# A change to a kernel

A Trainium2 kernel in raw Bass. Each change is traced through the code before it is run; then its result is given, and at the end why.

## The inputs

From the reference program:

~~~python
kernel_name = 'mk_lm_tower_d1_tok_ids256_r4_ca94a4'
~~~

The reference program's inputs, by name, type and shape:

~~~text
x: int32 [2, 1024]
L0_tok_embedding: float32 [32000, 64]
L0_tok_gates: float32 [32000]
L0_attn_ln_g: float32 [64]
L0_attn_ln_b: float32 [64]
L0_attn_w1: float32 [64, 64]
L0_attn_b1: float32 [64]
L0_attn_w2: float32 [64, 64]
L0_attn_b2: float32 [64]
L0_attn_w3: float32 [64, 64]
L0_attn_b3: float32 [64]
L0_attn_down_w: float32 [64, 128]
L0_attn_down_b: float32 [64]
L0_attn_hconv_w: float32 [64, 64, 3]
L0_attn_hconv_b: float32 [64]
L0_attn_f_inproj: float32 [2, 256, 64]
L0_attn_f_convw: float32 [2, 128, 4]
L0_attn_f_convb: float32 [2, 128]
L0_attn_f_xproj: float32 [2, 36, 128]
L0_attn_f_dtw: float32 [2, 128, 4]
L0_attn_f_dtb: float32 [2, 128]
L0_attn_f_Alog: float32 [2, 128, 16]
L0_attn_f_D: float32 [2, 128]
L0_attn_f_outw: float32 [2, 64, 128]
L0_attn_f_rms: float32 [2, 64]
L0_attn_b_inproj: float32 [2, 256, 64]
L0_attn_b_convw: float32 [2, 128, 4]
L0_attn_b_convb: float32 [2, 128]
L0_attn_b_xproj: float32 [2, 36, 128]
L0_attn_b_dtw: float32 [2, 128, 4]
L0_attn_b_dtb: float32 [2, 128]
L0_attn_b_Alog: float32 [2, 128, 16]
L0_attn_b_D: float32 [2, 128]
L0_attn_b_outw: float32 [2, 64, 128]
L0_attn_b_rms: float32 [2, 64]
L0_ffn_gate_w: float32 [64, 64]
L0_ffn_lattice_weights: float32 [64, 64, 64]
L0_ffn_out_w: float32 [64, 64]
L0_ffn_out_b: float32 [64]
L0_ffn_ln_g: float32 [64]
L0_ffn_ln_b: float32 [64]
~~~

## The kernel

This version passes the check below. Parts that the changes do not touch are left out, as marked.

~~~python
from contextlib import ExitStack
import concourse.bass as bass
from concourse import mybir
F32 = mybir.dt.float32
F32R = mybir.dt.float32r
I32 = mybir.dt.int32
U32 = mybir.dt.uint32
ALU = mybir.AluOpType
ACT = mybir.ActivationFunctionType
AX_X = mybir.AxisListType.X
P = 128
V, D = 32000, 64
NB, T = 2, 1024
J = T // P
NC = NB * J
HALF = NC // 2 * D
DI, NS, TAPS, RANK = 128, 16, 4, 4
GR = P // NS
NG = DI // GR
H = 512
BLOCKS = 4
STEPS = 2 * NG
E, TOPK = 64, 6
ES, DS = 16, 8
NE, ND = E // ES, D // DS
# ... lines 26 to 30 left out
WX, WZ, CW, XB, XC, X4, DTW = 0, 128, 256, 512, 640, 768, 896
RMS, CONVB, DTB, WPACK = 1024, 1025, 1026, 1027
RES = NG + 1
IDN, SUM, ONE, IOTA, CEPS, C1, CPACK = 0, 128, 256, 384, 448, 449, 450
SEL, SELE, SPACK = 0, 1024, 1536
# ... lines 36 to 52 stand in the diff
def step_no(unit, s):
    return 2 * STEPS * unit[0] + STEPS * unit[1] + s
def unit_no(unit):
    return 2 * unit[0] + unit[1]
def prep_no(unit, kind, k=0):
    i, b = unit
    if kind == K_MS:
        if isinstance(i, int) and unit == (0, 0):
            return k + 1
        i, b = (i, 0) if b else (i - 1, 1)
    first = 0 if b else 1
    at = {K_XI: 2 * k, K_Z: 2 * k + 1, K_DT: 4, K_DP: 4 + first + k, K_MS: 6 + first + k,
          K_BC: 8 + first + k}[kind]
    if isinstance(i, int) and (i, b) == (BLOCKS - 1, 1) and kind == K_BC:
        at -= 2
    return 2 + PER_BLOCK * i + 13 * b + at + 1
def x_at(i, b):
    return (NB * (i % 2) + b) * T
def x_no(slot, b, half):
    return 4 * slot + 2 * b + half + 1
# ... lines 73 to 75 left out
    first = until(s - 1) + 1 if s > -AHEAD else 0
    return [(u, t % STEPS) for t in range(first, until(s) + 1) for u in ((cur if t < STEPS else nxt),) if u is not None]
def run_slots(loop, slot, prepare, normalise, opening, close):
# ... lines 79 to 118 left out
    rest_of_block(BLOCKS - 1, True)
def tower_kernel(nc, ids, table, wpack, outw, res, consts, spack, mpack, rows, lattice, out):
    with ExitStack() as ctx:
        def sb(name, shape, dt=F32):
            return ctx.enter_context(nc.sbuf_tensor(name, shape, dt))
        def sem(name):
            return ctx.enter_context(nc.semaphore(name))
        stack = [sb(f"stack{b}", [P, 4 * T], F32R) for b in range(NB)]
# ... lines 127 to 133 stand in the diff
        reside = sb("reside", [P, BLOCKS * RES])
        alog = sb("alog", [P, BLOCKS * NG])
        neg_a = sb("neg_a", [P, BLOCKS * NG])
        last_h = sb("last_h", [P, NG])
        a_cur, a_next = sb("a_cur", [P, NG]), sb("a_next", [P, NG])
        wraw = sb("wraw", [P, WPACK])
        out_w = sb("out_w", [P, P])
        w_xi = sb("w_xi", [P, 2 * DI])
        w_z = sb("w_z", [D, DI])
        w_dt = sb("w_dt", [P, DI])
        skip = sb("skip", [P, DI])
# ... lines 145 to 160 left out
        xs = cut(2 * NB * T)
        after_xs = place[0]
        xn2 = cut(T + 4)
        scr_a, scr_b, scr_c, scr_r = cut(T), cut(T), cut(T), cut(T)
        dl, uu = cut(T), cut(T)
        xi, sz, brep, crep = [cut(T)], [cut(T)], [cut(T)], [cut(T)]
# ... lines 167 to 171 left out
        yz = [cut(H) for _ in range(2)]
# ... lines 173 to 176 left out
        o_a, o_b = ([cut(J * D) for _ in range(NB)] for _ in range(2))
# ... lines 178 to 182 left out
        c_cat, c_feat = [cut(T) for _ in range(NB)], [cut(T) for _ in range(NB)]
        c_a, c_b, c_rest, c_weighed, c_x = ([cut(J * D) for _ in range(NB)] for _ in range(5))
        assert place[0] <= after_spare
        c_mean = [hn[:, b * J * D:(b + 1) * J * D] for b in range(NB)]
        c_gate = [x2[:, b * J * D:(b + 1) * J * D] for b in range(NB)]
# ... lines 188 to 191 left out
        x_stack, gate_stack = stack[0][:, 0:2 * T], stack[0][:, 2 * T:4 * T]
# ... lines 193 to 208 left out
        w_in, outw_in, outw_zero, shifted = sem("w_in"), sem("outw_in"), sem("outw_zero"), sem("shifted")
# ... lines 210 to 216 left out
        xl_turned, xl_kept, x1_made, x1_kept = sem("xl_turned"), sem("xl_kept"), sem("x1_made"), sem("x1_kept")
        x1_again, x1_zero, x2_made, x2_kept, conv_made = sem("x1_again"), sem("x1_zero"), sem("x2_made"), sem("x2_kept"), sem("conv_made")
        a_capped, a_exp, a_neg, a_copied, a_fetched, xn_zero = sem("a_capped"), sem("a_exp"), sem("a_neg"), sem("a_copied"), sem("a_fetched"), sem("xn_zero")
        x_ready, x_squared, r_ready = sem("x_ready"), sem("x_squared"), sem("r_ready")
        xn_ready, w_scaled, xi_ready, z_ready = sem("xn_ready"), sem("w_scaled"), sem("xi_ready"), sem("z_ready")
        prep_mm, prep_read = sem("prep_mm"), sem("prep_read")
# ... lines 223 to 226 left out
        bx_done, scan_done, hc_done, hc_summed = sem("bx_done"), sem("scan_done"), sem("hc_done"), sem("hc_summed")
        skip_made, yz_done, out_mm = sem("skip_made"), sem("yz_done"), sem("out_mm")
        cat_act, cat_dve, down_made, down_step = sem("cat_act"), sem("cat_dve"), sem("down_made"), sem("down_step")
        q_turned, q_kept, y3_made = sem("q_turned"), sem("q_kept"), sem("y3_made")
        x3_turned, x3_kept, gate_made, gate_step = sem("x3_turned"), sem("x3_kept"), sem("gate_made"), sem("gate_step")
        gate_exp, rep_made, rep_kept = sem("gate_exp"), sem("rep_made"), sem("rep_kept")
        gate_turned, gate_high, gate_low = sem("gate_turned"), sem("gate_high"), sem("gate_low")
        x3_high, x3_low = sem("x3_high"), sem("x3_low")
# ... lines 235 to 243 left out
        made = 0
# ... lines 245 to 268 left out
        SPREADS = [part for m in sorted(SPREAD_AT) for part in SPREAD_AT[m]]
        REP_BANKS = 5
        def factors(m):
            b, n = divmod(m, NZB)
            ei, di = divmod(n, ND)
            after = max(SPREADS.index((b, NE + di)), SPREADS.index((b, ei))) + 1
            return xrep[di], srep[ei], 2 * after
        def products_until(eng, m):
            if sum(k < m for k in dve_z):
# ... lines 278 to 289 stand in the diff
                    eng.wait_ge(prep_read, prep_no(last, K_Z, 1))
                ops.tensor_tensor(xn2[0:D, 3:3 + T], xs[0:D, bass.ds(x_at(i, b), T)],
# ... lines 292 to 301 stand in the diff
        @block.sync
        def _(sp):
            sp.dma_start(idx_i[:, :], ids.rearrange("b (p j) -> p b j", j=J)).then_inc(ids_in, 16)
            sp.dma_start(cst[:, :], consts).then_inc(cst_in, 16)
# ... lines 306 to 309 left out
            sp.dma_start(wraw[:, :], wpack[0:P, :]).then_inc(w_in, 16)
            sp.dma_start(out_w[:, 0:D], outw[0:P, :]).then_inc(outw_in, 16)
# ... lines 312 to 314 left out
            def stack_up(unit, which):
                for k, (part, made, moved) in enumerate(((hi, hi_made, hi_moved), (lo, lo_made, lo_moved))):
                    sp.wait_ge(made, 2 * unit_no(unit) + which + 1)
                    for side in range(2):
                        cols = slice((2 * which + side) * T, (2 * which + side + 1) * T)
# ... lines 320 to 377 left out
        def _(act):
# ... lines 379 to 396 left out
            def opening(b, k):
# ... lines 398 to 404 left out
                if k == 13:
                    for half in range(2):
                        q = 2 * b + half
                        act.wait_ge(xl_turned, q + 1)
                        nc.scalar.activation(feat_t[0:D, q * H:(q + 1) * H], bank[half][0:D, :], ACT.Identity,
                                             bias=mix[0:D, LNB:LNB + 1], scale=mix[0:D, LNG:LNG + 1]) \
                            .then_inc(xl_kept, 1)
                if k == 15:
                    x1_v = x1p[0:D, b * (T + 2) + 1:b * (T + 2) + 1 + T].rearrange("p (t j) -> p j t", j=J)
                    for half in range(2):
                        act.wait_ge(x1_made, 2 * b + half + 1)
# ... lines 416 to 421 stand in the diff
                if s == 10:
                    act.wait_ge(x_ready, x_no(i, b, 1))
                    if not isinstance(i, int) or w > 0:
# ... lines 425 to 491 stand in the diff
                    act.wait_ge(dta_ready, step_no(unit, 0))
                    nc.scalar.copy(a_cur[:, :], a_next[:, :]).then_inc(a_copied, 1)
                    act.wait_ge(a_copied, unit[0] + 1)
                elif t == 0 and unit[1] == 0:
                    act.wait_ge(a_copied, 1)
                g = group_of(t % NG)
                n = step_no(unit, t)
                act.wait_ge(da_mm, n + 1)
                if not (isinstance(n, int) and n < DTA_RING):
                    act.wait_ge(scan_done, n + 1 - DTA_RING)
                nc.scalar.activation(dta[t % DTA_RING], da_bank[t % DA_RING][:, :], ACT.Exp,
                                     scale=a_cur[:, g:g + 1]).then_inc(dta_ready, 1)
# ... lines 504 to 510 stand in the diff
                if s == 1 and cur is not None and cur[1] == 0:
                    if prev is not None:
# ... lines 513 to 519 stand in the diff
            def close(b, k):
                if k == 0:
                    act.wait_ge(x_ready, x_no(BLOCKS + 1, b, 1))
                    act.wait_ge(prep_read, prep_no((BLOCKS - 1, 1), K_BC, 3))
                    nc.scalar.copy(c_cat[b][0:D, :], xs[0:D, x_at(0, b):x_at(0, b) + T]).then_inc(cat_act, 1)
                if k == 5:
                    square(2, b, c_a[b], c_b[b])
# ... lines 527 to 553 stand in the diff
                    nc.scalar.copy(c_feat[b][:, 0:H], bank[6 + b][:, :]).then_inc(lat_kept, 1)
                if k == 6:
                    square(4, b, c_a[b], c_b[b])
# ... lines 557 to 559 left out
            for products, closing, ends in FFN_STEPS:
                for b, part in (part for m in products for part in SPREAD_AT.get(m, ())):
                    dst = srep[part] if part < NE else xrep[part - NE]
# ... lines 563 to 577 left out
        def _(dve):
# ... lines 579 to 609 left out
            def opening(b, k):
# ... lines 611 to 666 left out
                if k == 17:
# ... lines 668 to 673 left out
                    back = nc.vector.tensor_copy(xs[0:D, (NB + b) * T:(NB + b + 1) * T],
                                                 xs[0:D, b * T:(b + 1) * T][:, ::-1])
                    if b == 1:
                        back.then_inc(x_ready, 4)
            def prepare(unit, s):
                i, b = unit
                w = unit_no(unit)
                if s == 0 and b == 0:
                    dve.wait_ge(w_in, 16 * i + 16)
                    nc.vector.scalar_tensor_tensor(
                        w_xi[:, :].rearrange("p (a d) -> p a d", a=2),
                        wraw[:, WX:WX + DI].unsqueeze(1).to_broadcast([P, 2, DI]), wraw[:, RMS:RMS + 1],
                        wraw[:, CW:CW + 2 * DI].rearrange("p (a d) -> p a d", a=2), ALU.mult, ALU.mult)
                    nc.vector.tensor_scalar(w_z[:, :], wraw[0:D, WZ:WZ + DI], wraw[0:D, RMS:RMS + 1], None,
# ... lines 688 to 695 stand in the diff
                    nc.vector.tensor_tensor(lo[:, :], uu if k else dl, hi[:, :].bitcast(F32), ALU.subtract) \
                        .then_inc(lo_made, 1)
            def normalise(unit, s):
                if isinstance(unit[0], int) and unit == (0, 0):
                    pool_share_of_norm(dve, nc.vector, unit, s)
            def finish(unit, half):
                i, b = unit
                cols = slice(half * H, (half + 1) * H)
# ... lines 704 to 710 stand in the diff
                if not (isinstance(n, int) and n < H_RING):
                    dve.wait_ge(hc_done, n + 1 - H_RING)
                if half == 1:
                    initial = last_h[:, k:k + 1]
                    dve.wait_ge(last_saved, 4 * unit_no(unit) + k // 4 + 1)
# ... lines 716 to 719 left out
                nc.vector.tensor_tensor_scan(hst[t % H_RING], dta[t % DTA_RING], u_bank[t % U_RING][:, :], initial,
                                             ALU.mult, ALU.add).then_inc(scan_done, 1)
# ... lines 722 to 745 left out
            def close(b, k):
# ... lines 747 to 773 left out
                if k == 9:
                    dve.wait_ge(down_step, d0 + 4)
                    nc.vector.tensor_tensor(tiles(c_b[b]), tiles(c_a[b]), row_of(R_LNB, J), ALU.add) \
                        .then_inc(down_step, 1)
                if k == 10:
                    dve.wait_ge(down_step, d0 + 5)
                    nc.vector.tensor_tensor(c_a[b], c_b[b], x2[:, mine], ALU.mult).then_inc(down_step, 1)
                if k == 14:
                    dve.wait_ge(y3_made, b + 1)
                    nc.vector.tensor_tensor(h[:, mine], h[:, mine], p_bank[:, :], ALU.add).then_inc(down_step, 1)
                if k == 15:
                    dve.wait_ge(down_step, d0 + 7)
                    centre(n + 1, b, h[:, mine], c_x[b])
                if k == 18:
# ... lines 788 to 799 stand in the diff
                    dve.wait_ge(gate_made, b + 1)
                    nc.vector.tensor_copy(c_gate[b], p_bank[:, :]).then_inc(gate_step, 1)
                    dve.wait_ge(gate_step, g0 + 1)
                    for c in range(J):
                        last = nc.vector.max(top[:, 8 * c:8 * c + 8], c_gate[b][:, c * D:(c + 1) * D])
                    last.then_inc(top_done, 1)
                if k == 26:
                    dve.wait_ge(top_done, b + 1)
                    nc.vector.tensor_tensor(tiles(c_mean[b]), tiles(c_gate[b]),
                                            top_v[:, :, 0:1].to_broadcast([P, J, D]), ALU.subtract) \
                        .then_inc(gate_step, 1)
# ... lines 811 to 813 left out
                    for c in range(J):
                        last = nc.vector.match_replace(c_rest[b][:, c * D:(c + 1) * D], top[:, 8 * c:8 * c + 8],
                                                       c_gate[b][:, c * D:(c + 1) * D], -BIG)
                    last.then_inc(gate_step, 1)
                if k == 27:
                    dve.wait_ge(gate_step, g0 + 4)
                    nc.vector.tensor_tensor(c_b[b], c_rest[b], c_gate[b], ALU.not_equal).then_inc(gate_step, 1)
                if k == 28:
                    dve.wait_ge(gate_step, g0 + 5)
                    dve.wait_ge(gate_exp, b + 1)
                    nc.vector.tensor_tensor(c_weighed[b], c_b[b], c_mean[b], ALU.mult).then_inc(gate_step, 1)
                    dve.wait_ge(gate_step, g0 + 6)
                    nc.vector.tensor_reduce(stat_of(b, 9), tiles(c_weighed[b]), AX_X, ALU.add).then_inc(gate_step, 1)
                if k == 29:
                    dve.wait_ge(gate_step, g0 + 7)
                    nc.vector.reciprocal(stat_of(b, 10), stat_of(b, 9)).then_inc(gate_step, 1)
# ... lines 830 to 842 stand in the diff
                if k == 0:
                    nc.vector.tensor_tensor(tiles(c_x[b]), tiles(c_x[b]), row_of(R_OUTB, J), ALU.add) \
                        .then_inc(end_step, 1)
                if k == 4:
                    dve.wait_ge(end_step, e0 + 1)
                    for half, src in enumerate((bank[6 + b], bank[5])):
                        cols = slice(half * HALF // 2, (half + 1) * HALF // 2)
                        dve.wait_ge(proj_made, 2 * b + half + 1)
                        nc.vector.tensor_tensor(c_rest[b][:, cols], c_x[b][:, cols], src[:, 0:HALF // 2], ALU.add) \
# ... lines 852 to 870 left out
            for products, closing, ends in FFN_STEPS:
                for m in products:
                    if m in dve_z:
                        x, scores, after = factors(m)
# ... lines 875 to 877 left out
                        nc.vector.tensor_tensor(zring[m % ZRING], x, scores, ALU.mult).then_inc(z_dve, 1)
# ... lines 879 to 882 left out
        @block.tensor
        def _(pe):
            ident = cst[:, IDN:IDN + P]
# ... lines 886 to 903 stand in the diff
                        pe.wait_ge(x1_again, 2)
                    for half in range(2):
                        q = 2 * b + half
                        pe.wait_ge(xl_kept, q + 1)
                        nc.tensor.matmul(bank[2 + half][0:D, :], mix[0:D, W1:W1 + D], feat_t[0:D, q * H:(q + 1) * H],
# ... lines 909 to 911 left out
                    for m in range(J):
                        c = J * b + m
                        last = nc.tensor.matmul(bank[4][:, m * D:(m + 1) * D], feat_t[0:D, c * P:(c + 1) * P],
                                                mix[0:D, W2:W2 + D], start=True, stop=True)
                    last.then_inc(x2_made, 1)
                if k == 16:
# ... lines 918 to 920 left out
                    for half in range(2):
                        first = b * (T + 2) + half * H
                        nc.tensor.matmul(bank[half][0:D, :], mix[:, HCONV:HCONV + D], x1p[:, first:first + H],
                                         start=True, stop=False)
# ... lines 925 to 933 stand in the diff
                    nc.tensor.matmul(dst, lhs, rhs, start=True, stop=False)
# ... lines 935 to 982 stand in the diff
                first = (2 * which + side) * T + half * H
                return nc.tensor.matmul(dst[:, :], sel[:, SEL + g * P:SEL + (g + 1) * P],
                                        stack[unit[1]][:, first:first + H], start=True, stop=True)
            def sum_states(unit, t0):
                half, k0 = divmod(t0, NG)
# ... lines 988 to 1025 stand in the diff
                    pe.wait_ge(outw_zero, 1)
                    pe.wait_ge(x_ready, 8)
# ... lines 1028 to 1042 stand in the diff
                    if t == 0:
                        pe.wait_ge(hi_moved, 64 * unit_no(unit) + 32)
                        pe.wait_ge(lo_moved, 64 * unit_no(unit) + 32)
                    if not (isinstance(n, int) and n < DA_RING):
                        pe.wait_ge(dta_ready, n + 1 - DA_RING)
                    spread_step(unit, 0, t, da_bank[t % DA_RING]).then_inc(da_mm, 1)
                if s >= 6 and s % 4 == 2 and cur is not None:
# ... lines 1050 to 1056 stand in the diff
            def close(b, k):
                if k == 1:
                    pe.wait_ge(cat_act, b + 1)
                    pe.wait_ge(cat_dve, b + 1)
                    if b == 0:
                        pe.wait_ge(prep_read, prep_no((BLOCKS - 1, 1), K_BC, 3))
                    else:
                        pe.wait_ge(gate_low, 2)
                    cat_v = c_cat[b].rearrange("p (t j) -> p j t", j=J)
                    for m in range(J):
                        last = nc.tensor.matmul(p_bank[:, m * D:(m + 1) * D], cat_v[:, m, :],
                                                mix[:, DOWN:DOWN + D], start=True, stop=True)
# ... lines 1069 to 1097 stand in the diff
                    if b:
                        pe.wait_ge(end_step, 3)
                    for half, dst in enumerate((bank[6 + b], bank[5])):
                        r_ = slice(half * D, (half + 1) * D)
                        for m in range(4):
                            last = nc.tensor.matmul(dst[:, m * D:(m + 1) * D], c_feat[b][r_, m * P:(m + 1) * P],
                                                    mix[r_, OUTW:OUTW + D], start=True, stop=True)
                        last.then_inc(proj_made, 1)
            run_slots(pe.Fori, slot, prepare, normalise, opening, close)
            def use_product(m):
# ... lines 1108 to 1112 left out
                for half in range(2):
                    last = nc.tensor.matmul(bank[6 + b][half * D:(half + 1) * D, :], lat[:, n * D:(n + 1) * D],
# ... lines 1115 to 1217 left out
~~~

## The check

Each version is built for the chip and then run in the instruction-level simulator with its race detector on. The run must end, and the outputs must be finite and agree with the reference within bounds. A version can fail by a data race, a semaphore race, a deadlock, NaN or inf, wrong values, a read of memory that it has not written, or a refusal by the build. The simulator fills memory that was never written with NaN and refuses most reads of bytes that still belong to an earlier tile.

## Change 1, to the kernel above

~~~diff
--- before.py
+++ after.py
@@ -36,17 +36,19 @@
 W1, W2, W3, DOWN, GATEW, OUTW, HCONV = 0, 64, 128, 192, 256, 320, 384
 LNG, LNB, B1, HB, MPACK = 512, 513, 514, 515, 516
 R_B2, R_DOWNB, R_LNG, R_LNB, R_B3, R_OUTB, R_FG, R_FB = range(8)
-DA_RING, U_RING, DTA_RING, HC_RING, H_RING = 2, 3, 8, 8, 8
+DA_RING, U_RING, DTA_RING, HC_RING, H_RING = 2, 4, 8, 8, 8
+U_AHEAD = 2
 AHEAD = 4
-LEAD = {5: 1, 6: 2, 7: 2, 8: 1, 15: 1, 16: 2, 17: 2, 18: 1}
+LEAD = {7: 1, 8: 2, 9: 2, 10: 1, 16: 1, 17: 2, 18: 2, 19: 1}
 CUT = 9
-CLOSE = 7
+CLOSE = 8
 PER_BLOCK = 25
 ARENA = 34000
 ZRING = 6
 END = 12
 OPEN, OPEN_LAG = 18, 6
-OPEN_AT, OPEN_LATE = {11: 12, 15: 13, 16: 14, 18: 15}, {7: 16, 8: 17}
+OPEN_AT, OPEN_LATE = {11: 12, 15: 13, 16: 14, 18: 15}, {8: 16, 9: 17}
+BC_AT = (21, 25, 27, 29)
 K_XI, K_Z, K_DT, K_DP, K_MS, K_BC = range(6)
 def group_of(k):
     return (k % 4) * 4 + k // 4
@@ -127,7 +129,7 @@
         hi, lo = sb("hi", [P, T], F32R), sb("lo", [P, T], F32R)
         sel = sb("sel", [P, SPACK], F32R)
         bank = [ctx.enter_context(nc.psum_tensor(f"bank{i}", [P, H], F32)) for i in range(8)]
-        da_bank, u_bank, y_bank, p_bank = bank[0:2], bank[2:5], bank[5:7], bank[7]
+        da_bank, u_bank, y_bank, p_bank = bank[0:2], bank[2:6], bank[6], bank[7]
         cst = sb("cst", [P, CPACK])
         mix = sb("mix", [P, MPACK])
         row = sb("row", [P, 8 * D])
@@ -278,12 +280,10 @@
                 eng.wait_ge(z_dve, sum(k < m for k in dve_z))
             if sum(k < m for k in pool_z):
                 eng.wait_ge(z_pool, sum(k < m for k in pool_z))
-        def second_bank(b, k):
-            return bank[5] if b or k > 16 else bank[6]
         def pool_share_of_norm(eng, ops, unit, s):
             i, b = unit
             w = unit_no(unit)
-            if s == 23:
+            if s == 24:
                 eng.wait_ge(r_ready, w + 1)
                 if not isinstance(i, int) or w > 0:
                     last = (i, 0) if b else (i - 1, 1)
@@ -292,10 +292,10 @@
                                   scr_r[0:D, :], ALU.mult).then_inc(xn_ready, 1)
         def pool_share(eng, ops, unit, s):
             b, w = unit[1], unit_no(unit)
-            if s == 18:
+            if s == 20:
                 eng.wait_ge(dt_log, w + 1)
                 ops.tensor_tensor(dl, dl, scr_c, ALU.add).then_inc(dt_made, 1)
-            if s == 20:
+            if s == 22:
                 eng.wait_ge(dt_made, w + 1)
                 ops.tensor_tensor(uu, dl, xi[b], ALU.mult).then_inc(u_made, 1)
         block = ctx.enter_context(nc.Block())
@@ -416,6 +416,10 @@
                         nc.scalar.activation(x1_v[:, 4 * half:4 * half + 4, :],
                                              bank[2 + half][0:D, :].rearrange("p (j t) -> p j t", j=4),
                                              ACT.Identity, bias=mix[0:D, B1:B1 + 1]).then_inc(x1_kept, 1)
+            def log_of_mean(unit, half):
+                act.wait_ge(prep_mm, prep_no(unit, K_MS, half))
+                nc.scalar.activation(scr_r[0:D, half * H:(half + 1) * H], p_bank[0:D, :], ACT.Ln,
+                                     bias=eps[0:D, :]).then_inc(prep_read, 1)
             def normalise(unit, s):
                 i, b = unit
                 w = unit_no(unit)
@@ -425,67 +429,67 @@
                         act.wait_ge(xn_ready, w)
                     nc.scalar.activation(scr_r[0:D, :], xs[0:D, bass.ds(x_at(i, b), T)], ACT.Square) \
                         .then_inc(x_squared, 1)
-                if s == 17:
-                    for half, src in enumerate((p_bank, y_bank[1])):
-                        act.wait_ge(prep_mm, prep_no(unit, K_MS, half))
-                        nc.scalar.activation(scr_r[0:D, half * H:(half + 1) * H], src[0:D, :], ACT.Ln,
-                                             bias=eps[0:D, :]).then_inc(prep_read, 1)
+                if s == 18 and isinstance(i, int) and w == 0:
+                    log_of_mean(unit, 0)
+                    log_of_mean(unit, 1)
+                if s == 19:
                     act.wait_ge(prep_read, prep_no(unit, K_MS, 1))
                     nc.scalar.activation(scr_r[0:D, :], scr_r[0:D, :], ACT.Exp, scale=-0.5).then_inc(r_ready, 1)
             def prepare(unit, s):
                 i, b = unit
                 w = unit_no(unit)
                 later = not (isinstance(i, int) and w < 2)
-                if s == 1:
-                    act.wait_ge(prep_mm, prep_no(unit, K_XI, 0))
-                    nc.scalar.activation(xi[b][:, 0:H], p_bank[:, :], ACT.Identity,
+                if s in (1, 5):
+                    half = s // 5
+                    if half and later:
+                        act.wait_ge(yz_done, 2 * w - 2)
+                    act.wait_ge(prep_mm, prep_no(unit, K_XI, half))
+                    nc.scalar.activation(xi[b][:, half * H:(half + 1) * H], p_bank[:, :], ACT.Identity,
                                          bias=wraw[:, CONVB:CONVB + 1]).then_inc(prep_read, 1)
-                if s == 2:
-                    act.wait_ge(prep_mm, prep_no(unit, K_Z, 0))
-                    nc.scalar.copy(sz[b][:, 0:H], y_bank[0][:, :]).then_inc(prep_read, 1)
-                if s == 5:
-                    if later:
-                        act.wait_ge(yz_done, 2 * w - 2)
-                    act.wait_ge(prep_mm, prep_no(unit, K_XI, 1))
-                    nc.scalar.activation(xi[b][:, H:2 * H], p_bank[:, :], ACT.Identity,
-                                         bias=wraw[:, CONVB:CONVB + 1]).then_inc(prep_read, 1)
-                    act.wait_ge(prep_mm, prep_no(unit, K_Z, 1))
-                    nc.scalar.copy(sz[b][:, H:2 * H], y_bank[0][:, :]).then_inc(prep_read, 1)
-                if s == 7:
-                    if b == 0:
-                        act.wait_ge(prep_mm, prep_no(unit, K_DT))
-                        nc.scalar.copy(w_dt[:, :], p_bank[:, 0:DI]).then_inc(prep_read, 1)
+                if s in (3, 9):
+                    half = s // 9
+                    act.wait_ge(prep_mm, prep_no(unit, K_Z, half))
+                    nc.scalar.copy(sz[b][:, half * H:(half + 1) * H], p_bank[:, :]).then_inc(prep_read, 1)
+                if s == 9:
                     act.wait_ge(prep_read, prep_no(unit, K_Z, 1))
                     nc.scalar.activation(xi[b], xi[b], ACT.Silu).then_inc(xi_ready, 1)
                     nc.scalar.activation(sz[b], sz[b], ACT.Silu).then_inc(z_ready, 1)
-                if s == 8 and b == 0 and not isinstance(i, int):
-                    nc.scalar.copy(a_next[:, :], neg_a[:, bass.ds(i * NG, NG)]).then_inc(a_fetched, 1)
-                if s in (12, 13):
-                    half = s - 12
-                    src = (p_bank, y_bank[1])[half]
+                if s == 11 and b == 0:
+                    act.wait_ge(prep_mm, prep_no(unit, K_DT))
+                    nc.scalar.copy(w_dt[:, :], p_bank[:, 0:DI]).then_inc(prep_read, 1)
+                    if not isinstance(i, int):
+                        nc.scalar.copy(a_next[:, :], neg_a[:, bass.ds(i * NG, NG)]).then_inc(a_fetched, 1)
+                if s in (13, 15):
+                    half = (s - 13) // 2
                     act.wait_ge(prep_mm, prep_no(unit, K_DP, half))
-                    nc.scalar.activation(scr_a[:, half * H:(half + 1) * H], src[:, :], ACT.Abs,
+                    nc.scalar.activation(scr_a[:, half * H:(half + 1) * H], p_bank[:, :], ACT.Abs,
                                          bias=wraw[:, DTB:DTB + 1]).then_inc(dt_abs, 1)
-                    nc.scalar.activation(dl[:, half * H:(half + 1) * H], src[:, :], ACT.Relu,
+                    nc.scalar.activation(dl[:, half * H:(half + 1) * H], p_bank[:, :], ACT.Relu,
                                          bias=wraw[:, DTB:DTB + 1]).then_inc(prep_read, 1)
-                if s == 14:
+                if s == 16:
                     act.wait_ge(dt_abs, 2 * w + 2)
                     nc.scalar.activation(scr_b[:, :], scr_a[:, :], ACT.Exp, scale=-1.0).then_inc(dt_exp, 1)
-                if s == 17:
+                if s == 18:
+                    after = None
+                    if not (isinstance(i, int) and unit == (BLOCKS - 1, 1)):
+                        after = (i + 1, 0) if b else (i, 1)
+                        log_of_mean(after, 0)
                     act.wait_ge(dt_exp, w + 1)
                     nc.scalar.activation(scr_c[:, :], scr_b[:, :], ACT.Ln, bias=one).then_inc(dt_log, 1)
-                if s in (21, 25):
-                    k = (s - 21) // 4
+                    if after is not None:
+                        log_of_mean(after, 1)
+                if s in (23, 26):
+                    k = (s - 23) // 3
                     act.wait_ge(u_made if k else dt_made, w + 1)
                     if k or not (isinstance(i, int) and w == 0):
                         act.wait_ge(hi_moved, 64 * w + 32 * k)
                         act.wait_ge(lo_made, 2 * w + k)
                     nc.scalar.copy(hi[:, :], uu if k else dl).then_inc(hi_made, 1)
-                if s in (24, 25, 27, 28):
-                    k = (24, 25, 27, 28).index(s)
-                    dst, src = ((brep[b], p_bank), (crep[b], y_bank[0]))[k % 2]
+                if s in BC_AT:
+                    k = BC_AT.index(s)
                     act.wait_ge(prep_mm, prep_no(unit, K_BC, k))
-                    nc.scalar.copy(dst[:, k // 2 * H:(k // 2 + 1) * H], src[:, :]).then_inc(prep_read, 1)
+                    nc.scalar.copy((brep, crep)[k % 2][b][:, k // 2 * H:(k // 2 + 1) * H], p_bank[:, :]) \
+                        .then_inc(prep_read, 1)
             def factor(unit, t):
                 if t == 0 and unit[1] == 0 and not isinstance(unit[0], int):
                     act.wait_ge(a_fetched, unit[0])
@@ -504,7 +508,7 @@
             def keep_out(unit, half):
                 i, b = unit
                 act.wait_ge(out_mm, 2 * unit_no(unit) + half + 1)
-                nc.scalar.copy(xs[0:D, bass.ds(x_at(i, b) + half * H, H)], y_bank[half][0:D, :]).then_inc(x_ready, 1)
+                nc.scalar.copy(xs[0:D, bass.ds(x_at(i, b) + half * H, H)], p_bank[0:D, :]).then_inc(x_ready, 1)
             def slot(cur, prev, nxt, s):
                 for unit, t in factor_steps(cur, nxt, s):
                     factor(unit, t)
@@ -513,7 +517,7 @@
                         act.wait_ge(hc_summed, step_no(cur, 0) - 4)
                     nc.scalar.activation(skip[:, :], cst[:, IDN:IDN + P], ACT.Copy,
                                          scale=reside[:, bass.ds(cur[0] * RES + NG, 1)]).then_inc(skip_made, 1)
-                if s == 22 and cur is not None:
+                if s == 23 and cur is not None:
                     keep_out(cur, 0)
                 if s == 6 and prev is not None:
                     keep_out(prev, 1)
@@ -527,27 +531,27 @@
                 if k == 7:
                     deviation(2, b)
                 if k == 12:
-                    for half, src in enumerate((p_bank, second_bank(b, k))):
+                    for half in range(2):
                         act.wait_ge(q_turned, 2 * b + half + 1)
-                        nc.scalar.copy(c_feat[b][0:D, half * H:(half + 1) * H], src[0:D, :]).then_inc(q_kept, 1)
+                        nc.scalar.copy(c_feat[b][0:D, half * H:(half + 1) * H], p_bank[0:D, :]).then_inc(q_kept, 1)
                 if k == 17:
                     square(3, b, c_x[b], c_mean[b])
                 if k == 19:
                     deviation(3, b)
-                if k == 22:
-                    for half, src in enumerate((p_bank, second_bank(b, k))):
-                        act.wait_ge(x3_turned, 2 * b + half + 1)
-                        nc.scalar.copy(c_feat[b][0:D, half * H:(half + 1) * H], src[0:D, :]).then_inc(x3_kept, 1)
-                        cols = slice((2 * b + half) * H, (2 * b + half + 1) * H)
-                        nc.scalar.copy(x_stack[0:D, cols], src[0:D, :]).then_inc(x3_high, 1)
+                if k in (21, 22):
+                    half = k - 21
+                    act.wait_ge(x3_turned, 2 * b + half + 1)
+                    cols = slice((2 * b + half) * H, (2 * b + half + 1) * H)
+                    nc.scalar.copy(c_feat[b][0:D, half * H:(half + 1) * H], p_bank[0:D, :]).then_inc(x3_kept, 1)
+                    nc.scalar.copy(x_stack[0:D, cols], p_bank[0:D, :]).then_inc(x3_high, 1)
                 if k == 27:
                     act.wait_ge(gate_step, 9 * b + 2)
                     nc.scalar.activation(c_mean[b], c_mean[b], ACT.Exp).then_inc(gate_exp, 1)
-                if k == 31:
-                    for half, src in enumerate((p_bank, second_bank(b, k))):
-                        act.wait_ge(gate_turned, 2 * b + half + 1)
-                        cols = slice((2 * b + half) * H, (2 * b + half + 1) * H)
-                        nc.scalar.copy(gate_stack[0:D, cols], src[0:D, :]).then_inc(gate_high, 1)
+                if k in (30, 31):
+                    half = k - 30
+                    act.wait_ge(gate_turned, 2 * b + half + 1)
+                    cols = slice((2 * b + half) * H, (2 * b + half + 1) * H)
+                    nc.scalar.copy(gate_stack[0:D, cols], p_bank[0:D, :]).then_inc(gate_high, 1)
             def end(b, k):
                 if k == 1:
                     act.wait_ge(z_used, NZB * (b + 1))
@@ -688,8 +692,8 @@
                                             ALU.mult).then_inc(w_scaled, 1)
                 if isinstance(i, int) and w == 0:
                     pool_share(dve, nc.vector, unit, s)
-                if s in (22, 26):
-                    k = (s - 22) // 4
+                if s in (24, 27):
+                    k = (s - 24) // 3
                     dve.wait_ge(hi_made, 2 * w + k + 1)
                     if k or not (isinstance(i, int) and w == 0):
                         dve.wait_ge(lo_moved, 64 * w + 32 * k)
@@ -704,7 +708,7 @@
                 dve.wait_ge(hc_summed, step_no(unit, NG * (half + 1)))
                 if half == 0:
                     dve.wait_ge(z_ready, unit_no(unit) + 1)
-                nc.vector.tensor_tensor(yz[half], y_bank[half][:, :], sz[b][:, cols], ALU.mult).then_inc(yz_done, 1)
+                nc.vector.tensor_tensor(yz[half], y_bank[:, :], sz[b][:, cols], ALU.mult).then_inc(yz_done, 1)
             def scan(unit, t):
                 half, k = divmod(t, NG)
                 n = step_no(unit, t)
@@ -788,12 +792,12 @@
                     sum_squares(n + 1, b, c_mean[b])
                 if k == 20:
                     scale(n + 1, b, c_x[b], c_x[b])
-                if k == 23:
-                    for half, src in enumerate((p_bank, second_bank(b, k))):
-                        cols = slice((2 * b + half) * H, (2 * b + half + 1) * H)
-                        dve.wait_ge(x3_high, 2 * b + half + 1)
-                        nc.vector.tensor_tensor(x_stack[D:2 * D, cols], src[0:D, :], x_stack[0:D, cols].bitcast(F32),
-                                                ALU.subtract).then_inc(x3_low, 1)
+                if k in (21, 23):
+                    half = (k - 21) // 2
+                    cols = slice((2 * b + half) * H, (2 * b + half + 1) * H)
+                    dve.wait_ge(x3_high, 2 * b + half + 1)
+                    nc.vector.tensor_tensor(x_stack[D:2 * D, cols], p_bank[0:D, :], x_stack[0:D, cols].bitcast(F32),
+                                            ALU.subtract).then_inc(x3_low, 1)
                 top = top8[:, b * J * 8:(b + 1) * J * 8]
                 top_v = top.rearrange("p (c k) -> p c k", k=8)
                 if k == 25:
@@ -830,13 +834,12 @@
                     dve.wait_ge(gate_step, g0 + 8)
                     nc.vector.tensor_tensor(tiles(c_gate[b]), tiles(c_weighed[b]), of_tile(stat_of(b, 10)),
                                             ALU.mult).then_inc(gate_step, 1)
-                if k == 32:
-                    for half, src in enumerate((p_bank, second_bank(b, k))):
-                        cols = slice((2 * b + half) * H, (2 * b + half + 1) * H)
-                        dve.wait_ge(gate_high, 2 * b + half + 1)
-                        nc.vector.tensor_tensor(gate_stack[D:2 * D, cols], src[0:D, :],
-                                                gate_stack[0:D, cols].bitcast(F32), ALU.subtract) \
-                            .then_inc(gate_low, 1)
+                if k in (30, 32):
+                    half = (k - 30) // 2
+                    cols = slice((2 * b + half) * H, (2 * b + half + 1) * H)
+                    dve.wait_ge(gate_high, 2 * b + half + 1)
+                    nc.vector.tensor_tensor(gate_stack[D:2 * D, cols], p_bank[0:D, :],
+                                            gate_stack[0:D, cols].bitcast(F32), ALU.subtract).then_inc(gate_low, 1)
             def end(b, k):
                 mine = slice(b * J * D, (b + 1) * J * D)
                 e0, n = 5 * b, 4
@@ -886,18 +889,18 @@
             pe.wait_ge(cst_in, 16)
             pe.wait_ge(mix_in, 16)
             pe.wait_ge(sel_done, 1)
-            def turn_batch(src, banks, made):
-                for half, dst in enumerate(banks):
-                    for m in range(4):
-                        c = 4 * half + m
-                        last = nc.tensor.transpose(dst[0:D, m * P:(m + 1) * P], src[:, c * D:(c + 1) * D], ident)
-                    last.then_inc(made, 1)
+            def turn(src, half, dst, made):
+                for m in range(4):
+                    c = 4 * half + m
+                    last = nc.tensor.transpose(dst[0:D, m * P:(m + 1) * P], src[:, c * D:(c + 1) * D], ident)
+                last.then_inc(made, 1)
             def opening(b, k):
                 if k == 12:
                     pe.wait_ge(ln_step[b], 10)
                     if b:
                         pe.wait_ge(x_ready, 2)
-                    turn_batch(o_b[b], bank[0:2], xl_turned)
+                    for half in range(2):
+                        turn(o_b[b], half, bank[half], xl_turned)
                 if k == 14:
                     if b:
                         pe.wait_ge(x1_kept, 2)
@@ -925,9 +928,9 @@
                         nc.tensor.matmul(bank[half][0:D, :], mix[0:D, HCONV + D:HCONV + 2 * D],
                                          x1p[0:D, first + 2:first + 2 + H], start=False, stop=True) \
                             .then_inc(conv_made, 1)
-            def product(n, dst, lhs, rhs, more=None, back=2):
-                if not (isinstance(n, int) and n <= back):
-                    pe.wait_ge(prep_read, n - back)
+            def product(n, dst, lhs, rhs, more=None):
+                if not (isinstance(n, int) and n == 1):
+                    pe.wait_ge(prep_read, n - 1)
                 if more is None:
                     nc.tensor.matmul(dst, lhs, rhs, start=True, stop=True).then_inc(prep_mm, 1)
                 else:
@@ -935,48 +938,46 @@
                     nc.tensor.matmul(dst, more[0], more[1], start=False, stop=True).then_inc(prep_mm, 1)
             def normalise(unit, s):
                 w = unit_no(unit)
-                if s in (13, 15):
-                    half = (s - 13) // 2
+                if s in (16, 18):
+                    half = (s - 16) // 2
                     pe.wait_ge(x_squared, w + 1)
-                    product(prep_no(unit, K_MS, half), (p_bank, y_bank[1])[half][:, :], cst[0:D, ONE:ONE + P],
+                    product(prep_no(unit, K_MS, half), p_bank[:, :], cst[0:D, ONE:ONE + P],
                             scr_r[0:D, half * H:(half + 1) * H])
             def prepare(unit, s):
                 i, b = unit
                 w = unit_no(unit)
+                before = (i, 0) if b else (i - 1, 1)
+                first = isinstance(i, int) and w == 0
                 if s == 0:
                     if b == 0:
                         pe.wait_ge(w_scaled, i + 1)
                     pe.wait_ge(xn_ready, w + 1)
                     pe.wait_ge(shifted, 16 * w + 16)
-                if s in (0, 3):
-                    half = s // 3
+                if s in (0, 4):
+                    half = s // 4
                     o = half * H
                     product(prep_no(unit, K_XI, half), p_bank[:, :], w_xi[:, 0:DI], xn2[:, o:o + H],
                             (w_xi[:, DI:2 * DI], xn2[:, o + 2:o + 2 + H]))
-                if s in (1, 4):
-                    half = (s - 1) // 3
+                if s in (2, 8):
+                    half = s // 8
                     o = half * H + 3
-                    product(prep_no(unit, K_Z, half), y_bank[0][:, :], w_z[:, :], xn2[0:D, o:o + H])
-                if s == 6 and b == 0:
+                    if half == 1 and not first:
+                        pe.wait_ge(x_ready, x_no(i + 1, b, 1))
+                    product(prep_no(unit, K_Z, half), p_bank[:, :], w_z[:, :], xn2[0:D, o:o + H])
+                if s == 10 and b == 0:
                     product(prep_no(unit, K_DT), p_bank[:, 0:DI], wraw[0:RANK, X4:X4 + DI],
                             wraw[0:RANK, DTW:DTW + DI])
-                if s in (11, 12):
-                    half = s - 11
+                if s in (12, 14):
+                    half = (s - 12) // 2
                     o = half * H
-                    if half == 0:
-                        pe.wait_ge(xi_ready, w + 1)
-                    elif not (isinstance(i, int) and w == 0):
-                        pe.wait_ge(x_ready, x_no(i + 1, b, 1))
-                    product(prep_no(unit, K_DP, half), (p_bank, y_bank[1])[half][:, :], w_dt[:, :],
-                            xi[b][:, o:o + H], back=1 if b == 0 and half == 0 else 2)
-                if s in (23, 24, 25, 27):
-                    k = (23, 24, 25, 27).index(s)
-                    o = k // 2 * H
-                    if k == 1 and not (isinstance(i, int) and w == 0):
-                        last = (i, 0) if b else (i - 1, 1)
-                        pe.wait_ge(x_ready, x_no(last[0] + 2, last[1], 0))
-                    product(prep_no(unit, K_BC, k), (p_bank, y_bank[0])[k % 2][:, :],
-                            wraw[:, XC:XC + P] if k % 2 else wraw[:, XB:XB + P], xi[b][:, o:o + H])
+                    pe.wait_ge(xi_ready, w + 1)
+                    product(prep_no(unit, K_DP, half), p_bank[:, :], w_dt[:, :], xi[b][:, o:o + H])
+                if s + 1 in BC_AT:
+                    k = BC_AT.index(s + 1)
+                    if k == 1 and not first:
+                        pe.wait_ge(x_ready, x_no(before[0] + 2, before[1], 0))
+                    product(prep_no(unit, K_BC, k), p_bank[:, :], wraw[:, XC:XC + P] if k % 2 else wraw[:, XB:XB + P],
+                            xi[b][:, k // 2 * H:(k // 2 + 1) * H])
             def spread_step(unit, which, t, dst):
                 half, k = divmod(t, NG)
                 side, g = divmod(group_of(k), NG // 2)
@@ -988,38 +989,40 @@
                 n = step_no(unit, t0 + 3)
                 pe.wait_ge(hc_done, n + 1)
                 if k0 == 0:
-                    if not (isinstance(unit[0], int) and unit_no(unit) == 0):
-                        last = (unit[0], 0) if unit[1] else (unit[0] - 1, 1)
-                        pe.wait_ge(x_ready, x_no(last[0] + 2, last[1], half))
-                    if isinstance(unit[0], int) and unit == (BLOCKS - 1, 1):
-                        pe.wait_ge(prep_read, prep_no(unit, K_BC, 3))
-                        if half == 1:
-                            pe.wait_ge(q_kept, 2)
-                    else:
-                        nxt = (unit[0] + 1, 0) if unit[1] else (unit[0], 1)
-                        kind = K_Z if half == 0 else K_DP if isinstance(nxt[0], int) and nxt == (BLOCKS - 1, 1) else K_MS
-                        after = nxt if kind != K_MS else (nxt[0] + 1, 0) if nxt[1] else (nxt[0], 1)
-                        pe.wait_ge(prep_read, prep_no(after, kind, 1))
+                    done = 2 * unit_no(unit) + half
+                    if not (isinstance(done, int) and done == 0):
+                        pe.wait_ge(yz_done, done)
                     if half == 0:
                         pe.wait_ge(z_ready, unit_no(unit) + 1)
                         pe.wait_ge(skip_made, unit[0] + 1)
                     for q in range(4):
-                        nc.tensor.matmul(y_bank[half][32 * q:32 * q + 32, :], skip[:, 32 * q:32 * q + 32],
+                        nc.tensor.matmul(y_bank[32 * q:32 * q + 32, :], skip[:, 32 * q:32 * q + 32],
                                          xi[unit[1]][:, half * H:(half + 1) * H], start=True, stop=False,
                                          tile_position=(0, 32 * q))
                 for k in range(k0, k0 + 4):
                     q, m = divmod(group_of(k), 4)
-                    last = nc.tensor.matmul(y_bank[half][32 * q:32 * q + 32, :],
+                    last = nc.tensor.matmul(y_bank[32 * q:32 * q + 32, :],
                                             cst[:, SUM + m * 32:SUM + (m + 1) * 32], hcr[(t0 + k - k0) % HC_RING],
                                             start=False, stop=(k0 == NG - 4), tile_position=(0, 32 * q))
                 last.then_inc(hc_summed, 4)
             def out_product(unit, half):
                 pe.wait_ge(yz_done, 2 * unit_no(unit) + half + 1)
-                if unit[1] == 0 and half == 0:
-                    pe.wait_ge(outw_in, 16 * unit[0] + 16)
-                nc.tensor.matmul(y_bank[half][:, :], cst[0:D, IDN:IDN + P],
+                i, b = unit
+                if isinstance(i, int) and i == BLOCKS - 1 and (b or half):
+                    pe.wait_ge(prep_read, prep_no(unit if b else (i, 1), K_BC, 3))
+                    if b and half:
+                        pe.wait_ge(gate_step, 1)
+                    elif b:
+                        pe.wait_ge(down_step, 7)
+                elif half:
+                    pe.wait_ge(prep_read, prep_no((i + 1, b), K_XI, 1))
+                else:
+                    pe.wait_ge(prep_read, prep_no((i + 1, 0) if b else (i, 1), K_BC, 0))
+                if b == 0 and half == 0:
+                    pe.wait_ge(outw_in, 16 * i + 16)
+                nc.tensor.matmul(p_bank[:, :], cst[0:D, IDN:IDN + P],
                                  xs[0:D, bass.ds(x_at(*unit) + half * H, H)], start=True, stop=False)
-                nc.tensor.matmul(y_bank[half][:, :], out_w[:, :], yz[half], start=False, stop=True) \
+                nc.tensor.matmul(p_bank[:, :], out_w[:, :], yz[half], start=False, stop=True) \
                     .then_inc(out_mm, 1)
             def slot(cur, prev, nxt, s):
                 if s == -AHEAD:
@@ -1028,15 +1031,14 @@
                     pe.wait_ge(x1_kept, 4)
                     pe.wait_ge(x1_again, 4)
                     pe.wait_ge(x2_kept, 2)
-                unit, t = (cur, s + 1) if s + 1 < STEPS else (nxt, 0)
-                if unit is not None and s + 1 >= 0:
+                unit, t = (cur, s + U_AHEAD) if s + U_AHEAD < STEPS else (nxt, s + U_AHEAD - STEPS)
+                if unit is not None and t >= 0:
                     n = step_no(unit, t)
                     if t == 0:
                         pe.wait_ge(hi_moved, 64 * unit_no(unit) + 64)
                         pe.wait_ge(lo_moved, 64 * unit_no(unit) + 64)
-                    back = U_RING if t >= U_RING else t + STEPS - (STEPS - 1 - (STEPS - 1 - t) % U_RING)
                     if not (isinstance(n, int) and n < U_RING):
-                        pe.wait_ge(scan_done, n + 1 - back)
+                        pe.wait_ge(scan_done, n + 1 - U_RING)
                     spread_step(unit, 1, t, u_bank[t % U_RING]).then_inc(u_mm, 1)
                 for unit, t in factor_steps(cur, nxt, s):
                     n = step_no(unit, t)
@@ -1050,7 +1052,7 @@
                     sum_states(cur, s - 6)
                 if s == 2 and prev is not None:
                     sum_states(prev, STEPS - 4)
-                if s == 21 and cur is not None:
+                if s == 22 and cur is not None:
                     out_product(cur, 0)
                 if s == 5 and prev is not None:
                     out_product(prev, 1)
@@ -1069,29 +1071,39 @@
                     last.then_inc(down_made, 1)
                 if k == 11:
                     pe.wait_ge(down_step, 7 * b + 6)
-                    turn_batch(c_a[b], (p_bank, second_bank(b, k)), q_turned)
+                    turn(c_a[b], 0, p_bank, q_turned)
+                if k == 12:
+                    pe.wait_ge(q_kept, 2 * b + 1)
+                    turn(c_a[b], 1, p_bank, q_turned)
                 if k == 13:
                     pe.wait_ge(q_kept, 2 * b + 2)
                     for m in range(J):
                         last = nc.tensor.matmul(p_bank[:, m * D:(m + 1) * D], c_feat[b][0:D, m * P:(m + 1) * P],
                                                 mix[0:D, W3:W3 + D], start=True, stop=True)
                     last.then_inc(y3_made, 1)
-                if k == 21:
+                if k == 20:
                     if b == 0:
                         pe.wait_ge(x_ready, x_no(BLOCKS + 1, 1, 0))
                     pe.wait_ge(ln_step[b], 20)
-                    turn_batch(c_x[b], (p_bank, second_bank(b, k)), x3_turned)
+                    turn(c_x[b], 0, p_bank, x3_turned)
+                if k == 22:
+                    pe.wait_ge(x3_low, 2 * b + 1)
+                    turn(c_x[b], 1, p_bank, x3_turned)
                 if k == 24:
                     pe.wait_ge(x3_kept, 2 * b + 2)
-                    pe.wait_ge(x3_low, 2 * b + 1)
+                    pe.wait_ge(x3_low, 2 * b + 2)
                     for m in range(J):
                         last = nc.tensor.matmul(p_bank[:, m * D:(m + 1) * D], c_feat[b][0:D, m * P:(m + 1) * P],
                                                 mix[0:D, GATEW:GATEW + D], start=True, stop=True)
                     last.then_inc(gate_made, 1)
                 if k == 30:
+                    if b == 0:
+                        pe.wait_ge(x_ready, x_no(BLOCKS + 1, 1, 1))
                     pe.wait_ge(gate_step, 9 * b + 9)
-                    pe.wait_ge(x3_low, 2 * b + 2)
-                    turn_batch(c_gate[b], (p_bank, second_bank(b, k)), gate_turned)
+                    turn(c_gate[b], 0, p_bank, gate_turned)
+                if k == 31:
+                    pe.wait_ge(gate_low, 2 * b + 1)
+                    turn(c_gate[b], 1, p_bank, gate_turned)
             def end(b, k):
                 if k == 3:
                     pe.wait_ge(lat_kept, b + 1)
~~~

### Trace

1. Hunks in order.
- Constants: `U_RING` 3→4, `U_AHEAD = 2`, new `LEAD`, `CLOSE` 8, `OPEN_LATE` moved, `BC_AT` added.
- Banks: `u_bank` = 2..5, `y_bank` = bank 6 only, `p_bank` = 7.
- `second_bank` goes; the norm share moves to slot 24, the dt shares to 20 and 22.
- ACT: `log_of_mean` added; xi/z/dt/dp/mean/B/C evacuations all read `p_bank`, most at new slots; `keep_out` reads `p_bank`, half 0 at 23.
- ACT close: x3 and gate copies split by half; the q copies stay at k 12 and both read `p_bank`.
- DVE: hi/lo at 24 and 27; `finish` reads bank 6; x3_low at k 21/23, gate_low at k 30/32.
- PE: `turn` per half; `product` waits on n-1; new product slots; `sum_states`, `out_product`, u ring and close use the new banks and waits.

2. Does the product numbering still match issue order? `prep_no` is unchanged: for b=0, offsets XI0 0, Z0 1, XI1 2, Z1 3, DT 4, DP 5-6, MS 7-8, BC 9-12. PE slots are 0, 2, 4, 8, 10, 12/14, 16/18, then `s + 1 in BC_AT` at 20, 24, 26, 28. ACT slots are 1, 3, 5, 9, 11, 13/15, 18/18, 21, 25, 27, 29. Both follow the offsets. For b=1, offsets 13+0..13+11 end at 24, and `PER_BLOCK` is 25. Unit (3,1) has no MS and `at -= 2`. The count agrees.

3. First trips: `product` MS0 of (0,0) is n=1 with no wait; MS1 is n=2 and waits for prep_read 1. ACT at s=18 runs `log_of_mean(unit, 0)` after prep_mm 1, then half 1 after prep_mm 2. PE at s=18 is released by the first log, so no cycle. XI0 of (0,0) is n=3 and waits for 2.

4. Middle trip of the mean logs: they now sit in `prepare` of (i,b) with `after` = the next unit. PE MS0 at 16 waits for the DP1 read (ACT 15); MS1 at 18 waits for the MS0 read, which ACT issues before its scr_c work. The Exp at 19 waits for prep_read of MS1. scr_r half 0 is overwritten only after `prep_mm` MS0, and MS1 reads the other half. For (3,1), `after` is None, matching the numbering.

5. p_bank against the output products. `out_product(cur, 0)` at 22 waits for the read of BC0 of the next unit (ACT 21). Its own reader is `keep_out` at 23. BC1 at PE 24 waits for `x_no(before[0] + 2, before[1], 0)`; for unit (0,1) that is 8+0+0+1 = 9, the first increment past the initial 8. Half 1 at slot 5 waits for XI1 of (i+1,b), read by ACT at 5; Z1 at 8 waits for `x_no(i + 1, b, 1)`. For unit (1,0) that is 8+0+1+1 = 10, which is (0,0) half 1. For unit (0,1) it is 8, already met, and there is no previous unit. Every bank 7 handover is waited for.

6. xi and sz reuse. sz half 0 is written at ACT 3 with no yz_done wait of its own. The reader was `finish(prev, 0)`; PE waited for that yz_done in `out_product` a block earlier, and Z0's `prep_mm` comes later in PE order (the Trainium skill's PSUM page says matmuls start and complete in program order). sz half 1 at 9 follows ACT's wait `yz_done, 2 * w - 2` at slot 5, which also guards xi half 1.

7. DP and DT. w_dt is written at 11 by the read DP0 waits for (n-1) when b=0. For b=1 the predecessor is Z1 and w_dt is already present. Both halves wait for `xi_ready`. The old `back` special case is covered by n-1.

8. Single y bank. Half 0 is summed at s=6, 10, 14, 18; half 1 starts at 22 and waits for yz_done 2w+1, raised by `finish(cur, 0)` after it reads bank 6. The next unit's half 0 at slot 6 waits for 2w', raised by `finish(prev, 1)`, whose sums closed at slot 2. `start=True` therefore meets a drained bank. The slot of `finish` is left out; it needs only sums issued at 18, and scans up to 21 need u spreads issued by PE slot 19, so PE's wait at 22 makes no cycle.

9. u ring: 32 % 4 = 0, so banks rotate evenly across units. Step n waits for `scan_done, n + 1 - U_RING`. t=0 of the first unit is issued at s=-2, after the s=-4 waits on opening readers of banks 2-4. A middle step, s=10, issues t=12 and needs scan 8 done, in DVE's slot 9. t=31 is issued at 29, and t=0 of the next unit at 30, after hi_moved 64w+64 from the copy at slot 26. Bank 5's next use is the end projection, far later.

10. uu is rewritten at 22: is the old lo read finished? PE waited for `lo_moved` 64w+64, w being the previous unit's number, at the previous unit's t=0 (slot 30, or s=-2 for the first unit), and all later preps descend from PE. Ordered. For dl, ACT has already waited for u_made and lo_made 2w+1.

11. Close with `CLOSE = 8`, taking k = s-8 since `run_slots` is left out. (3,0) half 1 is kept at 6, before k=0, and k=0 waits for x_ready. `out_product((3,1), 0)` at 22 is k=14: it waits for `down_step, 7`, DVE's seventh increment at k=14, which needs only y3 from PE k=13. The next p_bank use, k=20, waits for x_no(5,1,0). Half 1 at slot 37 (k=29) waits for gate_step 1, the k=25 read. k=30 waits for x_no(5,1,1), made by ACT at slot 38.

12. Suspicion: at slot 38 ACT must run `keep_out` before close k=30, or it waits on gate_turned while PE waits on x_ready. The order inside `run_slots` is left out and cannot be claimed as a fault.

13. Split transposes. q: PE k=12 waits for q_kept 2b+1, and ACT k=12 copies half 0 before waiting for half 1. x3: PE 20, ACT 21, DVE 21, then PE 22 waits for x3_low 2b+1, ACT 22, DVE 23, and PE 24 waits for x3_low 2b+2. Gate: gate_step 9 comes from DVE's k=29 block, ahead of its k=30 wait on gate_high, so PE 30 → ACT 30 → DVE 30 → PE 31 → ACT 31 → DVE 32 runs through. For b=1, k=1 waits for gate_low 2.

14. Operands: each ACT/DVE op has at most one PSUM input, 4-byte types and 512 columns, one bank. No new SBUF is added. Uses of `turn_batch`, `second_bank` or `y_bank[...]` in left-out lines cannot be seen.

15. Weighing: no printed line gives a failure. The riskiest access is the output product in `p_bank` among the prep products, closed by `pe.wait_ge(x_ready, x_no(i + 1, b, 1))` and its BC1 twin. The remaining risk is the hidden slot order at 38, a hang if reversed. A pass is forecast.

Verdict before the run: it passes the check (chance of passing: 80 in 100).

### Result

The version passed the check.

## Why change 1 passed

A near version failed with a data race:

~~~text
RaceCondition: Single-core race (core 0)
READ(out_w) without proper synchronization with prior op WRITE(out_w) that updates outw_in to 32, but this READ only waited on outw_in >= 16. The prior op is SDMA packets on HWDGE queue of SP (qSPDynamicHW) engines 0,1,2,3,4,5,6,7,8,9,10,11,12,13,14,15 (#37 on engine 0).
Prior Instruction I-156 :  SP DMACopy out=[dt.float32@out_w_set:[[128, 128], [1, 64]], R64[SP_bcreg0_lo:SP_bcreg0_hi]] in=[dt.float32@in_outw_set:R[SP_tmp_154][[64, 128], [1, 64]], R64[SP_bcreg0_lo:SP_bcreg0_hi]] queue=qSPDynamicHW mode=Copy oob_is_err=True cce_op=AluOpType.bypass single_packet=False ant_dge_precooked=True  update:S[outw_in]+=16
[cut]
~~~

From that version to this one:

~~~diff
--- before.py
+++ after.py
@@ -1019,4 +1019,6 @@
                 else:
                     pe.wait_ge(prep_read, prep_no((i + 1, 0) if b else (i, 1), K_BC, 0))
+                if b == 0 and half == 0:
+                    pe.wait_ge(outw_in, 16 * i + 16)
                 nc.tensor.matmul(p_bank[:, :], cst[0:D, IDN:IDN + P],
                                  xs[0:D, bass.ds(x_at(*unit) + half * H, H)], start=True, stop=False)
~~~

`out_w` is a single buffer whose first columns an SP DMA refills for each block. `out_product` reads it in `nc.tensor.matmul(p_bank[:, :], out_w[:, :], yz[half], ...)`. The change rewrites this function (new destination, new `prep_read` waits) and could easily have lost the load wait. It keeps it as `if b == 0 and half == 0:` with `pe.wait_ge(outw_in, 16 * i + 16)`. This asks for 16 in block 0 and 32 in block 1. The block's other three products follow on the same PE stream, behind that wait.

The near version lacks exactly those two lines. Its message names a READ(out_w) against the SP DMACopy that brings `outw_in` to 32, ordered only by `outw_in >= 16`. The reader is likely the first product of block 1. No wait on `outw_in` is left in it, so the 16 came from waits on other semaphores. The `prep_read`, `yz_done` and bank waits say nothing about that DMA.

The message states the rule, and the skill page on DMA agrees: data has landed only at the full completion increment, and each DMA adds 16. The new `p_bank` handovers are closed by printed waits such as `pe.wait_ge(x_ready, x_no(i + 1, b, 1))`. No run removed those waits, so their necessity is not run.

On a chip. No chip run of this version is shown, and a pass in the simulator leaves that open.

The trace in hindsight. The forecast was right. Step 5 carried most of it: the recounted values 9, 10 and 8 agree with `x_no`, and each output product in `p_bank` has a wait before it and one after its reader. Steps 8, 9 and 11 also recount correctly. One gap remains: the trace examined `out_product` for its bank only and never mentioned `outw_in`, the wait whose absence broke the near version. Step 12 rested on the order inside `run_slots`, which is left out, and step 14 on possible old names in left-out lines. The pass settles both for the simulator and the build. Step 9's claim about bank 5's later use also leaned on left-out lines.

To carry over. When a change rewrites a function that also consumes a per-block DMA-loaded buffer, list every operand's load wait as well as the output bank's, and confirm its target grows with the block index.
